# A change to a kernel

A Trainium2 kernel in raw Bass. Each change is traced through the code before it is run; then its result is given, and at the end why.

## The inputs

From the reference program:

~~~python
kernel_name = 'mk_gnn_resnorm_d2_gnn_r8_30dd6c'
~~~

The reference program's inputs, by name, type and shape:

~~~text
x: float32 [6250, 128]
src: int32 [106250]
dst: int32 [106250]
edge_attr_3: float32 [106250, 3]
edge_type_4: int32 [106250]
edge_weight: float32 [106250]
L0_gnn_W_up0: float32 [32, 32]
L0_gnn_W_up1: float32 [32, 32]
L0_gnn_mlp_w0: float32 [8, 64]
L0_gnn_mlp_b0: float32 [64]
L0_gnn_mlp_w1: float32 [64, 64]
L0_gnn_mlp_b1: float32 [64]
L0_gnn_mlp_w2: float32 [64, 128]
L0_gnn_mlp_b2: float32 [128]
L0_gnn_W_out0: float32 [64, 32]
L0_gnn_W_out1: float32 [64, 32]
L1_gnn_W1: float32 [4, 256, 128]
L1_gnn_b1: float32 [4, 128]
L1_gnn_W2: float32 [4, 128, 128]
L1_gnn_b2: float32 [4, 128]
L1_gnn_attn_w: float32 [4, 256]
L1_gnn_attn_b: float32 [4]
L1_gnn_w_ih: float32 [384, 128]
L1_gnn_w_hh: float32 [384, 128]
L1_gnn_b_ih: float32 [384]
L1_gnn_b_hh: float32 [384]
L1_gnn_ln_gamma: float32 [128]
L1_gnn_ln_beta: float32 [128]
~~~

## The kernel

This version passes the check below. Parts that the changes do not touch are left out, as marked.

~~~python
import concourse.bass as bass
from concourse import mybir
from concourse.alu_op_type import AluOpType as ALU
from contextlib import ExitStack
P = 128
N = 6250
E = 106250
H = 128
MUL = 32
NB = 8
T = 4
WIN = 32
TPS = 8
PPS = TPS // 2
SLOTS = 4
LEAD = 2
LEAD_LONG = 6
STEPS = -(-E // (P * TPS))
TILES = STEPS * TPS
LTILES = TILES + 2 * TPS
NT = -(-N // P)
NP = NT * P
NACC = NP + 16
# ... lines 24 to 26 left out
PW = H + 1
HID = 64
ECH = 16
SPC = STEPS // (ECH // 2)
HALF = P * TPS // 2
LN_EPS = 1e-5
OUT_OF_RANGE = 1024.0
# ... lines 34 to 39 stand in the diff
END = NT - UN * UNITS // P
LAG = 3
LOOPS = STEPS // SLOTS
# ... lines 43 to 48 left out
def spread(ap, at, n):
    ap = ap.unsqueeze(at)
    shape = list(ap.shape)
    shape[at] = n
    return ap.to_broadcast(shape)
# ... lines 54 to 60 left out
    def then(self, ins):
        self.eng.wait_ge(self.sem, self.did(ins))
# ... lines 63 to 73 left out
def build(nc, a, out):
    top = ExitStack()
    with top:
        m = Mem(nc, top)
        k = dict(
            acc=m.sb("acc", [P, T * NACC]),
            ident=m.sb("ident", [P, P]),
# ... lines 81 to 87 left out
            part=m.sb("part", [P, 1]),
            idx1=m.sb("idx1", [P, SLOTS, TPS], u32), idx_in1=m.sems("idx_in1", SLOTS),
        )
        dram = dict(
# ... lines 92 to 97 left out
            x1=nc.dram_tensor("x1_d", [NP, H], f32).ap(),
            x1_t=nc.dram_tensor("x1_t_d", [P, CHUNKS * CH * P], f32).ap(),
            p_tab=nc.dram_tensor("p_tab_d", [NP * T, PW], f32).ap(),
# ... lines 101 to 127 left out
def first_mlp(m):
    return dict(
        h1=m.sb("h1", [P, HALF]), h2=m.sb("h2", [P, HALF]),
        ps_h=m.ps("ps_h", [P, HALF]), ps_x=m.ps("ps_x", [P, 512]), ps_w=m.ps("ps_w", [P, 2, TPS, H]),
# ... lines 132 to 134 left out
def layer0_silu(e, w, mlp, layer, value):
    mm, ok = (mlp["h1_mm"], mlp["h1_ok"]) if layer == 1 else (mlp["h2_mm"], mlp["h2_ok"])
    e.wait_ge(mm, value)
    e.activation(mlp[f"h{layer}"][:], mlp["ps_h"][:], ACT.Silu, bias=w[f"b{layer - 1}"][:]).then_inc(ok, 1)
def layer0_second(e, w, mlp, value):
    e.wait_ge(mlp["h1_ok"], value)
    e.matmul(mlp["ps_h"][:], w["w1"][:], mlp["h1"][:], start=True, stop=True).then_inc(mlp["h2_mm"], 1)
def layer0_third(e, w, mlp, h, value):
    e.wait_ge(mlp["h2_ok"], value)
    layer0_mlp3(e, w, mlp["h2"], mlp["ps_w"][:, h]).then_inc(mlp["w_mm"], 1)
# ... lines 145 to 155 left out
def node_views(k, later):
    at = 2 * NACC0
    v = {}
    for name, n in (("sums", 2 * UN), ("x_in", UN), ("x1", UN), ("x1_t", UN), ("p_buf", 2 * T * PW), ("w_out", 2 * H), ("bias", T * PW // 2),
                    ("x_in_e", END * P), ("x1_e", END * P), ("x1_te", END * P), ("p_buf_e", END * T * PW)):
        v[name] = k["acc"][:, at:at + n]
        at = at + n
# ... lines 163 to 182 left out
    for part, tab in enumerate((w["w_p"], w["w_q"])):
# ... lines 184 to 192 left out
    for to, source in pairs:
# ... lines 194 to 201 left out
def prepare(nc, a, k, dram, w, mlp):
    with ExitStack() as ctx:
        m = Mem(nc, ctx)
        acc = k["acc"]
        cols = SPC * HALF
        at = 2 * NACC0
# ... lines 208 to 216 left out
        past = over[:, PPS:PPS + LTILES // 2]
        over_i, over_r, full_r = m.sb("over_i", [P, 1], i32), m.sb("over_r", [P, 1]), m.sb("full_r", [P, 1])
# ... lines 219 to 245 left out
        ps_b = [mlp["ps_h"], mlp["ps_x"], m.ps("ps_b", [P, HALF])]
# ... lines 247 to 254 left out
        len_ok, len_st, exp_ok, norm_ok, root_ok, hits_ok, count_ok, idx_ok = (m.sem(n) for n in (
# ... lines 256 to 259 left out
        with nc.Block(no_gpsimd_drain=True) as block:
            @block.sync
            def _(e):
# ... lines 263 to 290 left out
                e.dma_start(dram["emb"][STEPS], k["zero"][0:2 * NB, :]).then_inc(stored, 16)
                for n, span in enumerate(spans):
                    e.wait_ge(exp_ok, n + 1)
                    first, steps = span.start // HALF, (span.stop - span.start) // HALF
# ... lines 295 to 302 left out
            def _(e):
# ... lines 304 to 307 left out
                e.dma_start(w_up[0:MUL, 0:MUL], a["W_up0"]).then_inc(ld_up, 16)
# ... lines 309 to 321 left out
                def square(s):
# ... lines 323 to 325 left out
                    e.activation(emb[:, s * HALF:(s + 1) * HALF], ps_b[s % BANKS][:], ACT.Square, bias=centre[:],
                                 scale=float(NB - 1)).then_inc(s_own, 1)
                in_order(node_rows, square)
                e.wait_ge(norm_ok, 1)
                e.activation(norm2[:], norm2[:], ACT.Sqrt).then_inc(root_ok, 1)
# ... lines 331 to 387 left out
            def _(e):
                own = Own(e, v_own)
                e.memset(acc[:, scratch:at], 0.0)
                e.wait_ge(ld_len, 16)
                own.then(e.tensor_scalar(beyond, length, 1.0, OUT_OF_RANGE, ALU.is_gt, ALU.mult))
                e.scalar_tensor_tensor(length, length, 0.0, beyond, ALU.max, ALU.add).then_inc(len_ok, 1)
                e.wait_ge(g_own, 8)
                own.then(e.tensor_scalar(centre_i[:], centre_i[:], NB - 1, None, ALU.bitwise_and))
# ... lines 396 to 402 stand in the diff
                e.wait_ge(ld_dst, 16 * 2)
                own.did(e.tensor_copy(dstf[:], dst_i[:]))
# ... lines 405 to 411 stand in the diff
                                        spread(of_step, 2, TPS), ALU.subtract))
                own.then(e.tensor_tensor(k["dloc"][:].rearrange(pairs, t=2), dstf[:].rearrange(pairs, t=2),
                                         spread(startf[:], 2, 2), ALU.subtract))
                e.wait_ge(ld_vec, 16)
                own.then(e.tensor_tensor(vec2, vec, vec, ALU.mult))
# ... lines 417 to 423 left out
                    own.then(e.tensor_scalar(b2_of[:, r:r + 1], k["part"][0:3, :], float(r), None, ALU.is_equal))
# ... lines 425 to 429 left out
                e.wait_ge(root_ok, 1)
# ... lines 431 to 459 left out
            def _(e):
# ... lines 461 to 478 left out
                def first(j):
# ... lines 480 to 505 left out
def gather_loop(e, idx, idx_in, table, buf, landed, used, gate, first=0):
# ... lines 507 to 520 left out
    for bank in range(2):
        e.matmul(ps_w[:, 4 * bank:4 * bank + 4, :], w["ones"][:], w["b2"][:], start=True, stop=False)
    for t in range(PPS):
        last = e.matmul(ps_w[:, 2 * t:2 * t + 2, :], h2[:, t * P:(t + 1) * P], w["w2"][:], start=False,
                        stop=t % 2 == 1)
    return last
class Messages:
    def __init__(self, m, tag):
        self.msg = m.sb("msg" + tag, [P, 2, TPS * H])
        self.ws = m.sb("ws" + tag, [P, TPS, MUL])
        self.vy = m.sb("vy" + tag, [P, TPS, 3, MUL])
        self.cols = [self.msg[:, b, :].rearrange("p (t i m) -> p t i m", t=TPS, m=MUL) for b in range(2)]
    def ws_product(self, e, wt, s):
        return e.tensor_tensor(self.ws[:], wt[:, :, 1, :], s, ALU.mult)
    def vy_product(self, e, v, y):
        return e.tensor_tensor(self.vy[:], v, spread(y, 3, MUL), ALU.mult)
    def w0_product(self, e, wt, s):
        return e.tensor_tensor(self.cols[0][:, :, 3, :], wt[:, :, 0, :], s, ALU.mult)
    def w2_product(self, e, wt, v):
        return e.tensor_tensor(self.cols[0][:, :, 0:3, :], spread(wt[:, :, 2, :], 2, 3), v, ALU.mult)
    def dot_sum(self, e, c):
# ... lines 542 to 547 stand in the diff
        return last
    def tile(self, t, b):
        return self.msg[:, b, t * H:(t + 1) * H]
def edges0(nc, a, k, dram, w, later, v, mlp):
    with ExitStack() as ctx:
# ... lines 553 to 557 left out
        stats, mv, rstd = m.sb("stats0", [P, END, 6]), m.sb("mv0", [P, END, 2]), m.sb("rstd0", [P, END])
        row_of = m.sb("row_of", [3, 3])
        ps_h, ps_x, ps_w = (mlp[n] for n in ("ps_h", "ps_x", "ps_w"))
        ps_a = m.ps("ps_a", [P, 2, 4, P])
        emb_in = m.sems("emb_in", 2)
        h1_mm, h2_ok, w_mm = (mlp[n] for n in ("h1_mm", "h2_ok", "w_mm"))
        used, gate, half_ok, plain_ok, ws_ok, y_ok, own, sum_mm, acc_own = (
            m.sem(n) for n in ("used", "gate0", "half_ok", "plain_ok", "ws_ok", "y_ok", "own0", "sum_mm", "acc_own"))
        later_ld, iota_ok, w_ok, w_own, sums_ok = (m.sem(n) for n in ("later_ld", "iota_ok", "w_ok", "w_own0",
                                                                                "sums_ok0"))
        o_mm, x_ld, x_used, own_x, gate_x, var_ok, root_ok, x1_ok, t_mm, t_ok, p_mm, p_even, p_odd = (
            m.sem(n + "_0") for n in ("o_mm", "x_ld", "x_used", "own_x", "gate_x", "var_ok", "root_ok", "x1_ok",
                                      "t_mm", "t_ok", "p_mm", "p_even", "p_odd"))
        x1_st, xt_st, p_st, pad_st = (m.sem(n + "_0") for n in ("x1_st", "xt_st", "p_st", "pad_st"))
        IOTA, OWN_X, HW = 3, 3, 2 * PW
        src_v = a["src"].bitcast(u32)
        x_g = a["x"].rearrange("(t p) f -> p t f", p=P)
        x1_g = dram["x1"].rearrange("(t p) f -> p t f", p=P)
# ... lines 576 to 584 stand in the diff
                def load_idx(j, u):
                    e.dma_start(idx[:, u, :], src_v[:, bass.ds(j * TPS, TPS)]).then_inc(idx_in[u], 16)
                def load_emb(j, h):
# ... lines 588 to 590 left out
                def load_x(g):
                    e.wait_ge(x_used, g + 1)
                    e.sem_inc(gate_x, 1)
                    e.dma_start(v["x_in"], x_g[:, bass.ds(g * UB, UB), :]).then_inc(x_ld, 16)
                def store_tables(g):
                    e.wait_ge(p_even, g * 2 + 2)
                    e.sem_inc(gate_x, 1)
                    e.wait_ge(p_odd, g * 2 + 3)
                    e.sem_inc(gate_x, 1)
                    e.dma_start(p_g[:, bass.ds(g * UB, UB), :], v["p_buf"]).then_inc(p_st, 16)
                def store_x1(g):
                    e.wait_ge(x1_ok, g + 1)
                    e.sem_inc(gate_x, 1)
                    e.dma_start(x1_g[:, bass.ds(g * UB, UB), :], v["x1"]).then_inc(x1_st, 16)
                def store_x1_t(g):
                    e.wait_ge(t_ok, g + 1)
                    e.sem_inc(gate_x, 1)
                    e.dma_start(dram["x1_t"][:, bass.ds(g * UN, UN)], v["x1_t"]).then_inc(xt_st, 16)
# ... lines 609 to 633 left out
                e.dma_start(dram["x1_t"][:, NP:], k["zero"][:, 0:CHUNKS * CH * P - NP]).then_inc(pad_st, 16)
# ... lines 635 to 643 left out
                steps(LAG, True, False)
                with e.Fori(LAG + 1, LOOPS - 1) as i:
                    steps(i, True, True)
# ... lines 647 to 666 stand in the diff
                e.sem_inc(gate, 1)
                gather_step(e, idx, dram["node0"], gx, landed, SLOTS - 1)
                gather_loop(e, idx, idx_in, dram["node0"], gx, landed, used, gate, first=1)
            @block.scalar
            def _(e):
                def components(j, h, tiles):
                    for t in tiles:
                        last = msgs[h].by_component(e, t, w["y"][:, bass.ds(j * TPS + t, 1), :]
                                                    .rearrange("p t c -> p (t c)"))
                    return last
# ... lines 677 to 682 left out
                def copy_sums(g, added):
                    e.wait_ge(acc_own, added + 2)
                    e.wait_ge(o_mm, g + 1)
                    e.sem_inc(gate_x, 1)
                    e.activation(v["sums"], acc[:, :, bass.ds(g * UN, UN)], ACT.Copy).then_inc(sums_ok, 1)
                def clear_sums(g):
                    e.wait_ge(sums_ok, g + 1)
# ... lines 690 to 721 stand in the diff
                        if not unit:
                            clear_high(j)
                        if unit and u == 0:
# ... lines 725 to 732 stand in the diff
                steps(LAG, True, False)
# ... lines 734 to 746 stand in the diff
                    e.wait_ge(emb_in[h], emb_value)
                    e.matmul(ps_h[:], w["w0"][:], emb[:, h, :], start=True, stop=True).then_inc(h1_mm, 1)
                def sums(h, b):
                    for t in range(TPS):
                        last = e.matmul(ps_a[:, h, b, :], msgs[h].tile(t, b), hot[:, h, t, :], start=t == 0,
                                        stop=t == TPS - 1)
                    return last
                def node_sums(sums, to):
                    for b in range(2):
                        last = e.matmul(to, sums[:, b, :], v["w_out"][:, b, :], start=b == 0, stop=b == 1)
                    return last
                def half_table(to, nodes, b):
                    some = slice(b * HW, (b + 1) * HW)
                    e.matmul(to[:, 0:HW], w["ones"][:], v["bias"][:, some], start=True, stop=False)
                    e.matmul(to[:, 0:HW], nodes, v["w_p"][:, some], start=False, stop=True).then_inc(p_mm, 1)
                def nodes_out(g):
                    e.wait_ge(sums_ok, g + 1)
                    e.wait_ge(p_odd, g * 2 + 1)
                    for t in range(UB):
                        last = node_sums(v["sums"][:, :, t * P:(t + 1) * P], ps_x[:, t * P:(t + 1) * P])
                    last.then_inc(o_mm, 1)
                def nodes_t(g):
                    e.wait_ge(x1_ok, g + 1)
                    for t in range(UB):
                        last = e.transpose(ps_x[:, t * P:(t + 1) * P], v["x1"][:, t, :], k["ident"][:])
                    last.then_inc(t_mm, 1)
                def table(g, t, b):
                    if b == 1:
                        e.wait_ge(p_even, g * 2 + (t + 1))
                    elif t == 1:
                        e.wait_ge(p_odd, g * 2 + 2)
# ... lines 778 to 783 stand in the diff
                        e.wait_ge(half_ok, j + 1)
                        e.wait_ge(acc_own, j + 1)
                        sums(h, 0)
                        e.wait_ge(plain_ok, j + 1)
                        if not last or u < SLOTS - 1:
                            layer0_third(e, w, mlp, 1 - h, j + 2)
                        if before and u == 0:
# ... lines 791 to 797 stand in the diff
                        e.wait_ge(plain_ok, j + 2)
                        e.wait_ge(y_ok, j + 1)
                        sums(h, 1).then_inc(sum_mm, 1)
                        if unit and u == 0:
# ... lines 802 to 808 stand in the diff
                            first(1 - h, i * (16 * SLOTS // 2) + 16 * (u // 2 + 1))
                e.sem_inc(acc_own, 1)
                e.sem_inc(plain_ok, 1)
                e.sem_inc(p_odd, 1)
                e.sem_inc(o_mm, 1)
                with e.Fori(0, LAG) as i:
                    steps(i, False, False)
                e.wait_ge(w_ok, 1)
                steps(LAG, True, False)
# ... lines 818 to 837 stand in the diff
                def one_hot(j, h):
                    e.tensor_tensor(hot[:, h], spread(ps_a[:, h, IOTA, :], 1, TPS),
                                    spread(w["dloc"][:, bass.ds(j * TPS, TPS)], 2, P), ALU.is_equal)
                def add(j, h):
                    e.load([reg], k["start"][0:1, bass.ds(j * PPS, 1)])
                    at = acc[:, :, bass.ds(e.snap(reg, min_val=0, max_val=N), P)]
# ... lines 844 to 879 stand in the diff
                    e.wait_ge(later_ld, 16 * N_LATER)
                    own_w.did(e.tensor_copy(v["bias_f"][:, :, H], later["att_b"][:]))
                    own_w.then(e.memset(w_out, 0.0))
                    for c in range(3):
                        rows, cols = slice(MUL * c, MUL * (c + 1)), slice(MUL + c, MUL + c + 3 * (MUL - 1) + 1, 3)
                        e.tensor_copy(w_out[rows, 0, cols], later["out_a"][rows, :])
                        e.tensor_copy(w_out[rows, 1, cols], later["out_b"][rows, :])
# ... lines 887 to 891 left out
                    for r in range(3):
                        own_w.then(e.tensor_scalar(row_of[:, r:r + 1], k["part"][0:3, :], float(r), None, ALU.is_equal))
                    whole = v["bias_f"].rearrange("p t n -> p (t n)")
                    split3(e, own_w, whole, *(v["parts"][:, r, :] for r in range(3)), whole)
                    own_w.then(e.tensor_scalar(v["bias"], v["parts"][:, 0, :], row_of[:, 0:1], None, ALU.mult))
                    for r in range(1, 3):
                        last = e.scalar_tensor_tensor(v["bias"], v["parts"][:, r, :], row_of[:, r:r + 1], v["bias"],
# ... lines 899 to 905 stand in the diff
                    e.wait_ge(landed[u], i * (16 * TPS) + 16 * TPS)
                    mine.vy_product(e, vec, y).then_inc(own, 1)
                    e.wait_ge(w_mm, j + 1)
# ... lines 909 to 914 stand in the diff
                    e.sem_inc(used, 1)
                    if not first:
                        add(j - 1, 1 - h)
                    e.wait_ge(own, j * 3 + 2)
                    mine.dot_sum(e, 2).then_inc(own, 1)
                    e.wait_ge(own, j * 3 + 3)
                    mine.w3_product(e, wt).then_inc(plain_ok, 1)
                    if before and u == 0:
                        table_out(i - (LAG + 1), 1)
# ... lines 924 to 930 stand in the diff
                        one_hot(j + 1, 1 - h)
                e.sem_inc(used, SLOTS)
                e.tensor_copy(ps_a[:, :, IOTA, :], spread(k["iota"][:, 0:P], 1, 2)).then_inc(iota_ok, 1)
                e.wait_ge(iota_ok, 1)
                one_hot(0, 0)
                messages(0, 0, first=True)
                e.wait_ge(mlp["row_st"], 16)
                e.memset(k["acc"][:, KEY_AT:KEY_AT + TPS * P // 2], 0.0).then_inc(acc_own, 1)
                for u in range(1, SLOTS):
                    messages(0, u)
                with e.Fori(1, LAG) as i:
                    for u in range(SLOTS):
                        messages(i, u)
                weights()
                for u in range(SLOTS):
                    messages(LAG, u, unit=True)
# ... lines 947 to 958 stand in the diff
class Turns:
    def __init__(self, turn, gate):
# ... lines 961 to 963 left out
    def emit(self, e, name, plan, done=0, index=()):
        for x in plan:
            if isinstance(x[0], int):
# ... lines 967 to 970 left out
                done = done + count * size
            else:
                who, work = x
                if who == name:
                    e.wait_ge(self.turn, done + 1)
                    e.sem_inc(self.gate, 1)
                    work(e, index).then_inc(self.turn, 1)
                done = done + 1
def run_if_left(nc, k, m, layer, plan):
    turns = Turns(m.sem("turn"), m.sem("turn_gate"))
    with nc.Block(no_gpsimd_drain=True) as block:
        def part(name):
# ... lines 983 to 993 left out
def arrived(e, sem, value, turn_nop):
    e.wait_ge(sem, value)
    e.sem_inc(turn_nop, 1)
    return e.nop()
def gather_all(e, idx, table, buf, sem):
# ... lines 999 to 1001 left out
def leftover0(nc, a, k, dram, w, v):
    with ExitStack() as ctx:
# ... lines 1004 to 1008 left out
        ps_h, ps_w, ps_a = m.ps("ps_hl", [P, HALF]), m.ps("ps_wl", [P, TPS, H]), m.ps("ps_al", [P, 2, P])
        dst = m.sb("dst_l", [P, TPS], i32)
        x_row, x1_t, p_buf = m.sb("x_row_l", [P, H]), m.sb("x1_tl", [P, P]), m.sb("p_buf_l", [P, 1, T * PW])
        stats, mv, rstd = (m.sb(n + "_l", [P, c]) for n, c in (("stats", 6), ("mv", 2), ("rstd", 1)))
        ps_p, out_l = m.ps("ps_pl", [P, 2, 512]), m.sem("out_l")
        p_g = dram["p_tab"].rearrange("(t p y) f -> p t (y f)", p=P, y=T)
        in_l, gather_l, nop = m.sem("in_l"), m.sem("gather_l"), m.sem("nop_l")
        src_v = a["src"].bitcast(u32)
        acc = k["acc"][:, 0:2 * NACC0].rearrange("p (b n) -> p b n", b=2)
# ... lines 1018 to 1027 left out
        def messages(e, index):
            e.tensor_copy(at_node[:], dst[:])
            msgs.ws_product(e, wt, x[:, :, 0, :])
            msgs.w0_product(e, wt, x[:, :, 0, :])
            msgs.w2_product(e, wt, x[:, :, 1:4, :])
            return msgs.vy_product(e, x[:, :, 1:4, :], w["y"][:, bass.ds(index[0] * TPS, TPS), :])
# ... lines 1034 to 1046 left out
        def add(e, index):
            at = acc[:, :, bass.ds(index[1] * P, P)]
            e.tensor_scalar(at_node[:], at_node[:], float(P), None, ALU.subtract)
            return e.tensor_tensor(at, at, ps_a[:], ALU.add)
# ... lines 1051 to 1056 left out
        def node_sums(e, index):
            for b in range(2):
                last = e.matmul(ps_a[:, 0, :], v["sums"][:, b, 0:P], v["w_out"][:, b, :], start=b == 0, stop=b == 1)
            return last
        def root(e, index):
            e.preload_act_table(ACT.Sqrt)
            return e.activation(rstd[:], rstd[:], ACT.Sqrt)
# ... lines 1064 to 1069 left out
        def store(e, index):
            nodes = bass.ds(index[0] * P, P)
            e.dma_start(dram["x1"][nodes, :], x_row[:]).then_inc(out_l, 16)
            e.dma_start(dram["x1_t"][:, nodes], x1_t[:]).then_inc(out_l, 16)
            e.dma_start(p_g[:, bass.ds(index[0], 1), :], p_buf[:]).then_inc(out_l, 16)
# ... lines 1075 to 1106 left out
def leftover1(nc, a, k, dram, w, out):
    with ExitStack() as ctx:
# ... lines 1109 to 1118 left out
        acc = k["acc"][:].rearrange("p (t n) -> p t n", t=T)
        x_t, agg, gate_r, gate_z, cand, diff, x_row, row = (m.sb(n + "_r", [P, P]) for n in (
            "x_t", "agg", "gate_r", "gate_z", "cand", "diff", "x_row", "row"))
        b_rz, stats, mv, rstd = (m.sb(n + "_r", [P, c]) for n, c in (("b_rz", 2), ("stats", 6), ("mv", 2), ("rstd", 1)))
        def load(e, index):
            j, = index
            cols = bass.ds(j * TPS, TPS)
            e.dma_start(idx[:], dram["p_idx"][:, cols]).then_inc(in_r, 16)
            e.dma_start(idx_q[:], dram["q_idx"][:, cols]).then_inc(in_r, 16)
            e.dma_start(dst[:], a["dst"][:, cols]).then_inc(in_r, 16)
# ... lines 1129 to 1133 left out
        def add_rows(e, index):
            cols = bass.ds(index[0] * TPS, TPS)
# ... lines 1136 to 1156 left out
        def add(e, index):
            at = acc[:, :, bass.ds(index[1] * P, P)]
            at_s = k["acc_s"][0:T, bass.ds(index[1] * P, P)]
            e.tensor_scalar(at_node[:], at_node[:], float(P), None, ALU.subtract)
            e.tensor_tensor(at_s, at_s, ps_s[:], ALU.add)
            return e.tensor_tensor(at, at, ps_g[:].rearrange("p (t n) -> p t n", t=T), ALU.add)
        def load_nodes(e, index):
            nodes = bass.ds(index[0] * P, P)
            e.dma_start(x_t[:], dram["x1_t"][:, nodes]).then_inc(in_r, 16)
            e.dma_start(x_row[:], dram["x1"][nodes, :]).then_inc(in_r, 16)
            return arrived(e, in_r, index[0] * 32 + (STEPS * 48 + 32), nop)
        def node_sums(e, index):
            nodes = bass.ds(index[0] * P, P)
            for t in range(T):
                e.matmul(ps_g[:, 0:P], w["w2"][:, t, :], acc[:, t, nodes], start=t == 0, stop=False)
            return e.matmul(ps_g[:, 0:P], w["b2"][:], k["acc_s"][:, nodes], start=False, stop=True)
# ... lines 1173 to 1185 left out
        def root(e, index):
            e.preload_act_table(ACT.Sqrt)
            return e.activation(rstd[:], rstd[:], ACT.Sqrt)
# ... lines 1189 to 1227 left out
def norm_apply(e, x, out, mv, rstd, tiles):
    for t in range(tiles.start, tiles.stop):
        last = e.tensor_scalar(out[:, t, :], x[:, t, :], mv[:, t, 0:1], rstd[:, t:t + 1],
                               ALU.subtract, ALU.mult)
    return last
def edges1(nc, k, dram, later, nodes, out):
    with ExitStack() as ctx:
# ... lines 1235 to 1251 left out
        iota, part = ps_row[:, 2 * PPS * WIN:2 * PPS * WIN + P], ps_row[:, 3 * P:3 * P + 1]
        landed = m.sems("landed1", SLOTS)
        win_in, row_in = m.sems("win_in", 2), m.sems("row_in", 2)
        (used, gate, hot_ok, hx_ok, e_mm, pre_ok, score_ok, hid_ok, sc_ok, sum_mm, acc_own, score_own, zero_ok) = (
            m.sem(n + "_1") for n in ("used", "gate", "hot_ok", "hx_ok", "e_mm", "pre_ok", "score_ok", "hid_ok",
                                      "sc_ok", "sum_mm", "acc_own", "score_own", "zero_ok"))
# ... lines 1258 to 1272 left out
        stats, mv, rstd = m.sb("stats_v", [P, 2, 6]), m.sb("mv_v", [P, 2, 2]), m.sb("rstd_v", [P, 2])
# ... lines 1274 to 1279 left out
        acc = k["acc"][:].rearrange("p (t n) -> p t n", t=T)
        x1_g = dram["x1"].rearrange("(t p) f -> p t f", p=P)
# ... lines 1282 to 1286 left out
        with nc.Block(no_gpsimd_drain=True) as block:
# ... lines 1288 to 1296 left out
            def _(e):
                regs = start_registers(e, "window")
                def load_xq(c):
                    e.dma_start(xq[c % 2], dram["x1_t"][:, c * (CH * P):(c + 1) * (CH * P)]).then_inc(xq_ld[c % 2], 16)
# ... lines 1301 to 1346 left out
                def load_x_t(g, n):
                    e.wait_ge(xt_used, g + 1)
                    e.dma_start(x_t[:, 0:n], dram["x1_t"][:, bass.ds(g * UN, n)]).then_inc(xt_ld, 16)
                def load_x_row(g, n):
                    e.wait_ge(xr_used, g + 1)
                    e.dma_start(x_row[:, 0:n // P, :], x1_g[:, bass.ds(g * (UN // P), n // P), :]).then_inc(xr_ld, 16)
                def store(g, n):
                    e.wait_ge(y_ok, g + 1)
# ... lines 1355 to 1369 left out
                e.wait_ge(xt_ld, 16 * (UNITS + 2))
                e.wait_ge(xr_ld, 16 * (UNITS + 2))
                e.wait_ge(y_st, 16 * (UNITS + 3))
# ... lines 1373 to 1385 left out
            def _(e):
# ... lines 1387 to 1407 left out
                def root(g, c):
                    e.preload_act_table(ACT.Sqrt)
                    e.wait_ge(var_ok, g * 2 + (c + 1))
                    e.activation(rstd[:], rstd[:], ACT.Sqrt).then_inc(root_ok, 1)
                    e.preload_act_table(ACT.Sigmoid)
                def table_out(c, s):
                    to = first_buf[:, c * CH + s, :] if c < AHEAD else q_buf[:, s, :]
                    if c >= AHEAD:
                        e.wait_ge(q_st[s], (c - AHEAD) * 16 + 16)
                    for b in range(2):
                        e.wait_ge(q_mm, c * (2 * CH) + (2 * s + b + 1))
                        e.activation(to[:, b * (2 * PW):(b + 1) * (2 * PW)], ps_u[:, b, 0:2 * PW], ACT.Copy)\
                            .then_inc(q_ev, 1)
# ... lines 1421 to 1478 left out
            def _(e):
                def receivers(h, q):
                    mine = groups[q]
# ... lines 1482 to 1486 left out
                def node_sums(g, n, steps_done):
                    nodes = bass.ds(g * UN, n)
                    e.wait_ge(acc_own, steps_done * PPS + 1)
                    e.wait_ge(score_own, steps_done * PPS + 1)
                    e.wait_ge(cand_ok, g + 1)
                    for t in range(T):
                        e.matmul(ps_u[:, 0, 0:n], w2[:, t, :], acc[:, t, nodes], start=t == 0, stop=False)
                    e.matmul(ps_u[:, 0, 0:n], b2[:], k["acc_s"][:, nodes], start=False, stop=True).then_inc(a_mm, 1)
# ... lines 1495 to 1649 left out
                def normalise(g, n, c, by_pool):
                    e.wait_ge(root_ok, g * 2 + (c + 1))
                    if not by_pool:
                        e.reciprocal(rstd[:], rstd[:]).then_inc(rec_ok, 1)
                        e.wait_ge(rec_ok, g * 2 + (c + 1))
                    for b in range(n // P):
                        last = e.tensor_scalar(mid[:, b, :], mid[:, b, :], mv[:, b, 0:1], rstd[:, b:b + 1],
                                               ALU.subtract, ALU.mult)
                    return last
# ... lines 1659 to 1682 left out
                def residual(g, n, by_pool=False):
                    rows = mid[:, 0:n // P, :]
                    normalise(g, n, 0, by_pool).then_inc(own_n, 1)
                    e.wait_ge(own_n, g * OWN_N + 3)
                    e.tensor_tensor(rows, rows, spread(gamma[:], 1, n // P), ALU.mult).then_inc(own_n, 1)
                    e.wait_ge(xr_ld, g * 16 + 16)
                    e.wait_ge(own_n, g * OWN_N + 4)
                    e.tensor_tensor(rows, rows, x_row[:, 0:n // P, :], ALU.add).then_inc(xr_used, 1)
                    e.wait_ge(xr_used, g + 2)
                    e.tensor_tensor(rows, rows, spread(beta[:], 1, n // P), ALU.add).then_inc(res_ok, 1)
                    e.wait_ge(res_ok, g + 1)
                    moments(g, n, 4)
# ... lines 1695 to 1713 left out
                e.tensor_copy(part, k["part"][:]).then_inc(iota_ok, 1)
# ... lines 1715 to 1800 left out
~~~

## The check

Each version is built for the chip and then run in the instruction-level simulator with its race detector on. The run must end, and the outputs must be finite and agree with the reference within bounds. A version can fail by a data race, a semaphore race, a deadlock, NaN or inf, wrong values, a read of memory that it has not written, or a refusal by the build. The simulator fills memory that was never written with NaN and refuses most reads of bytes that still belong to an earlier tile.

## Change 1, to the kernel above

~~~diff
--- before.py
+++ after.py
@@ -34,6 +34,7 @@
 UN = 2 * P
 UNITS = 23
 LAST = UN * UNITS
+BOUND = (NT - 1) * P
 CH = 3
 CHUNKS = -(-NT // CH)
 AHEAD = CHUNKS - 3 * SLOTS
@@ -396,7 +397,7 @@
                 e.tensor_scalar(centre[:], centre_i[:], -1.0, None, ALU.mult).then_inc(centre_ok, 1)
                 own.then(e.tensor_scalar(over_i[:], over_i[:], P - SLOTS, None, ALU.bitwise_and))
                 own.then(e.tensor_scalar(over_r[:], over_i[:], float(UN // SLOTS), -2.0 * UN, ALU.mult, ALU.add))
-                own.then(e.tensor_scalar(over_r[:], over_r[:], float(LAST), None, ALU.min))
+                own.then(e.tensor_scalar(over_r[:], over_r[:], float(BOUND), None, ALU.min))
                 own.did(e.tensor_scalar(full_r[:], k["part"][:], float(CH * P), float(CH * P - WIN), ALU.mult, ALU.add))
                 own.did(e.memset(one[:], 1.0))
                 own.did(e.memset(w["ones"][:], 1.0))
@@ -405,7 +406,7 @@
                 own.then(e.tensor_copy(startf[:], start_i[:]))
                 pairs = "p (g t) -> p g t"
                 of_step = startf[:].rearrange("p (j q) -> p j q", q=PPS)[:, :, 0]
-                own.then(e.scalar_tensor_tensor(startf[:], past, float(LAST), startf[:], ALU.min, ALU.max))
+                own.then(e.scalar_tensor_tensor(startf[:], past, float(BOUND), startf[:], ALU.min, ALU.max))
                 own.then(e.tensor_tensor(startf[:], startf[:], hit[:, 0:LTILES // 2], ALU.min))
                 own.did(e.tensor_copy(k["start"][:], startf[0:1, :]))
                 own.did(e.tensor_tensor(w["dloc"][:].rearrange(pairs, t=TPS), dstf[:].rearrange(pairs, t=TPS),
@@ -542,6 +543,8 @@
         return e.tensor_tensor(self.vy[:, :, 0, :], self.vy[:, :, 0, :], self.vy[:, :, c, :], ALU.add)
     def w3_product(self, e, wt):
         return e.tensor_tensor(self.cols[1][:, :, 3, :], wt[:, :, 3, :], self.vy[:, :, 0, :], ALU.mult)
+    def all_components(self, e, y):
+        return e.tensor_tensor(self.cols[1][:, :, 0:3, :], spread(self.ws[:], 2, 3), spread(y, 3, MUL), ALU.mult)
     def by_component(self, e, tile, y):
         for c in range(3):
             last = e.activation(self.cols[1][:, tile, c, :], self.ws[:, tile, :], ACT.Copy, scale=y[:, c:c + 1])
@@ -576,9 +579,11 @@
         p_g = dram["p_tab"].rearrange("(t p y) f -> p t (y f)", p=P, y=T)
         acc = k["acc"][:, 0:2 * NACC0].rearrange("p (b n) -> p b n", b=2)
         UB = UN // P
-        ends = [ps_h[:], ps_w[:, 0, 4:8, :].rearrange("p t f -> p (t f)"), ps_x[:],
-                ps_w[:, 1, 4:8, :].rearrange("p t f -> p (t f)"), ps_w[:, 0, 0:4, :].rearrange("p t f -> p (t f)"),
-                ps_w[:, 1, 0:4, :].rearrange("p t f -> p (t f)")]
+        flat = "p t f -> p (t f)"
+        w_bank = [[ps_w[:, h, 4 * b:4 * b + 4, :].rearrange(flat) for b in range(2)] for h in range(2)]
+        unit_bank = [ps_x[:], w_bank[0][0], w_bank[0][1], ps_h[:]]
+        ends = [w_bank[0][0], w_bank[0][1], ps_h[:], w_bank[1][0], w_bank[1][1], ps_a[:, 1].rearrange(flat)]
+        TWO, ONE = slice(0, END - 1), slice(END - 1, END)
         with nc.Block(no_gpsimd_drain=True) as block:
             @block.sync
             def _(e):
@@ -647,20 +652,26 @@
                 e.dma_start(v["x_in_e"], x_g[:, NT - END:NT, :]).then_inc(pad_st, 16)
                 steps(LOOPS - 1, True, True, last=True)
                 store_tables(UNITS - 1)
-                e.wait_ge(x1_ok, UNITS + 1)
-                e.dma_start(x1_g[:, NT - END:NT, :], v["x1_e"]).then_inc(pad_st, 16)
-                e.wait_ge(t_ok, UNITS + 1)
-                e.dma_start(dram["x1_t"][:, LAST:NP], v["x1_te"]).then_inc(pad_st, 16)
-                for t in range(END):
-                    e.wait_ge(p_even, 2 * UNITS + 1 + t)
-                    e.wait_ge(p_odd, 2 * UNITS + 2 + t)
-                    e.dma_start(p_g[:, NT - END + t, :], v["p_buf_e"][:, t, :]).then_inc(pad_st, 16)
+                def store_end(part, tiles):
+                    columns = slice(tiles.start * P, tiles.stop * P)
+                    for t in range(tiles.start, tiles.stop):
+                        e.wait_ge(p_even, 2 * UNITS + 1 + t)
+                        e.wait_ge(p_odd, 2 * UNITS + 2 + t)
+                        e.dma_start(p_g[:, NT - END + t, :], v["p_buf_e"][:, t, :]).then_inc(pad_st, 16)
+                    e.wait_ge(x1_ok, UNITS + part + 1)
+                    e.dma_start(x1_g[:, NT - END + tiles.start:NT - END + tiles.stop, :], v["x1_e"][:, tiles, :])\
+                        .then_inc(pad_st, 16)
+                    e.wait_ge(t_ok, UNITS + part + 1)
+                    e.dma_start(dram["x1_t"][:, LAST + columns.start:LAST + columns.stop], v["x1_te"][:, columns])\
+                        .then_inc(pad_st, 16)
+                store_end(0, TWO)
+                store_end(1, ONE)
                 e.wait_ge(later_ld, 16 * N_LATER)
                 for h in range(2):
                     e.wait_ge(emb_in[h], 16 * (STEPS // 2 - 1))
                 for s in (x1_st, xt_st, p_st):
                     e.wait_ge(s, 16 * (UNITS + 1))
-                e.wait_ge(pad_st, 16 * (4 + END))
+                e.wait_ge(pad_st, 16 * (6 + END))
             @block.gpsimd
             def _(e):
                 e.wait_ge(idx_in[SLOTS - 1], 16)
@@ -690,32 +701,31 @@
                     e.sem_inc(gate_x, 1)
                     e.activation(acc[:, :, bass.ds(g * UN, UN)], k["zero"][:].rearrange("p (b n) -> p b n", b=2),
                                  ACT.Copy)
-                def root(value, n):
-                    e.preload_act_table(ACT.Sqrt)
+                def root(value, tiles):
                     e.wait_ge(var_ok, value)
-                    e.activation(rstd[:, 0:n], rstd[:, 0:n], ACT.Sqrt).then_inc(root_ok, 1)
+                    e.activation(rstd[:, tiles], rstd[:, tiles], ACT.Sqrt).then_inc(root_ok, 1)
                 def nodes_t(g):
                     e.wait_ge(t_mm, g + 1)
                     e.wait_ge(xt_st, g * 16 + 16)
                     e.activation(v["x1_t"], ps_x[:, 0:UN], ACT.Copy).then_inc(t_ok, 1)
-                def table_out(g, t):
+                def table_out(g, t, bank=ps_x[:]):
                     e.wait_ge(p_mm, g * 4 + (2 * t + 2))
                     if t == 0:
                         e.wait_ge(p_st, g * 16 + 16)
-                    e.activation(v["p_buf"][:, t, HW:2 * HW], ps_x[:, 0:HW], ACT.Copy).then_inc(p_odd, 1)
+                    e.activation(v["p_buf"][:, t, HW:2 * HW], bank[:, 0:HW], ACT.Copy).then_inc(p_odd, 1)
                 def steps(i, unit, before, last=False):
                     for u in range(SLOTS):
                         j, h = i * SLOTS + u, u % 2
-                        e.wait_ge(ws_ok, j + 1)
-                        components(j, h, range(0, TPS // 2))
                         if not last or u < SLOTS - 2:
+                            e.wait_ge(ws_ok, j + 1)
+                            components(j, h, range(0, TPS // 2))
                             layer0_silu(e, w, mlp, 1, j + 3)
-                        components(j, h, range(TPS // 2, TPS)).then_inc(y_ok, 1)
+                            components(j, h, range(TPS // 2, TPS)).then_inc(y_ok, 1)
                         if before and u == 0:
                             table_out(i - (LAG + 1), 1)
                         if unit and u == 2:
                             nodes_t(i - LAG)
-                        if unit and u == 3:
+                        if unit and u == 3 and not last:
                             table_out(i - LAG, 0)
                         if not last or u < SLOTS - 2:
                             layer0_silu(e, w, mlp, 2, j + 3)
@@ -725,8 +735,10 @@
                             copy_sums(i - LAG, i * SLOTS)
                         if unit and u == 1:
                             clear_sums(i - LAG)
-                            root(i - (LAG - 1), UB)
-                            e.preload_act_table(ACT.Silu)
+                            e.preload_act_table(ACT.Sqrt)
+                            root(i - (LAG - 1), slice(0, UB))
+                            if not last:
+                                e.preload_act_table(ACT.Silu)
                 e.preload_act_table(ACT.Silu)
                 with e.Fori(0, LAG) as i:
                     steps(i, False, False)
@@ -734,13 +746,22 @@
                 with e.Fori(LAG + 1, LOOPS - 1) as i:
                     steps(i, True, True)
                 steps(LOOPS - 1, True, True, last=True)
-                table_out(UNITS - 1, 1)
-                root(UNITS + 1, END)
-                e.wait_ge(t_mm, UNITS + 1)
-                e.activation(v["x1_te"], ps_w[:, 1, 0:END, :].rearrange("p t f -> p (t f)"), ACT.Copy).then_inc(t_ok, 1)
-                for t in range(END):
+                def end_copy(part, tiles):
+                    n = (tiles.stop - tiles.start) * P
+                    e.wait_ge(t_mm, UNITS + part + 1)
+                    e.activation(v["x1_te"][:, tiles.start * P:tiles.stop * P], ps_x[:, 0:n], ACT.Copy).then_inc(t_ok, 1)
+                def end_out(t):
                     e.wait_ge(p_mm, 4 * UNITS + 2 * t + 2)
                     e.activation(v["p_buf_e"][:, t, HW:2 * HW], ends[2 * t + 1][:, 0:HW], ACT.Copy).then_inc(p_odd, 1)
+                table_out(UNITS - 1, 0, unit_bank[1])
+                root(UNITS + 1, TWO)
+                table_out(UNITS - 1, 1, unit_bank[3])
+                end_copy(0, TWO)
+                root(UNITS + 2, ONE)
+                end_out(0)
+                end_copy(1, ONE)
+                end_out(1)
+                end_out(2)
             @block.tensor
             def _(e):
                 def first(h, emb_value):
@@ -778,6 +799,19 @@
                     else:
                         e.wait_ge(t_ok, g + 1)
                     half_table(ps_x, v["x1_t"][:, t * P:(t + 1) * P], b)
+                def end_sums(added, part, tiles):
+                    e.wait_ge(acc_own, added)
+                    for t in range(tiles.start, tiles.stop):
+                        last = node_sums(acc[:, :, LAST + t * P:LAST + (t + 1) * P], ps_a[:, 0, t - tiles.start, :])
+                    last.then_inc(o_mm, 1)
+                def end_turn(part, tiles):
+                    e.wait_ge(x1_ok, UNITS + part + 1)
+                    for t in range(tiles.start, tiles.stop):
+                        at = (t - tiles.start) * P
+                        last = e.transpose(ps_x[:, at:at + P], v["x1_e"][:, t, :], k["ident"][:])
+                    last.then_inc(t_mm, 1)
+                def end_half(n):
+                    half_table(ends[n], v["x1_te"][:, (n // 2) * P:(n // 2 + 1) * P], n % 2)
                 def steps(i, unit, before, last=False):
                     for u in range(SLOTS):
                         j, h = i * SLOTS + u, u % 2
@@ -791,7 +825,7 @@
                             table(i - (LAG + 1), 1, 1)
                         if unit and u == 2:
                             nodes_t(i - LAG)
-                        if unit and u == 3:
+                        if unit and u == 3 and not last:
                             table(i - LAG, 0, 1)
                         if not last or u < SLOTS - 2:
                             layer0_second(e, w, mlp, j + 3)
@@ -802,7 +836,11 @@
                             nodes_out(i - LAG)
                         if unit and u == 2:
                             table(i - LAG, 0, 0)
-                        if unit and u == 3:
+                        if unit and u == 2 and last:
+                            end_sums(STEPS + 1, 0, TWO)
+                            for n in range(1, 4):
+                                half_table(unit_bank[n], v["x1_t"][:, (n // 2) * P:(n // 2 + 1) * P], n % 2)
+                        if unit and u == 3 and not last:
                             table(i - LAG, 1, 0)
                         if not last or u < SLOTS - 3:
                             e.wait_ge(h2_ok, j + 3)
@@ -818,20 +856,18 @@
                 with e.Fori(LAG + 1, LOOPS - 1) as i:
                     steps(i, True, True)
                 steps(LOOPS - 1, True, True, last=True)
-                table(UNITS - 1, 1, 1)
-                e.wait_ge(acc_own, STEPS + 2)
-                for t in range(END):
-                    last = node_sums(acc[:, :, LAST + t * P:LAST + (t + 1) * P], ps_w[:, 0, t, :])
-                last.then_inc(o_mm, 1)
-                e.wait_ge(x1_ok, UNITS + 1)
-                for t in range(END):
-                    last = e.transpose(ps_w[:, 1, t, :], v["x1_e"][:, t, :], k["ident"][:])
-                last.then_inc(t_mm, 1)
+                end_sums(STEPS + 2, 1, ONE)
+                e.wait_ge(p_even, 2 * UNITS)
+                e.wait_ge(p_odd, 2 * UNITS + 1)
+                end_turn(0, TWO)
                 e.wait_ge(t_ok, UNITS + 1)
-                e.wait_ge(p_odd, 2 * UNITS + 1)
-                for t in range(END):
-                    for b in range(2):
-                        half_table(ends[2 * t + b], v["x1_te"][:, t * P:(t + 1) * P], b)
+                for n in range(3):
+                    end_half(n)
+                end_turn(1, ONE)
+                end_half(3)
+                e.wait_ge(t_ok, UNITS + 2)
+                for n in range(4, 6):
+                    end_half(n)
             @block.vector
             def _(e):
                 reg = e.alloc_register("sum0_start")
@@ -844,36 +880,36 @@
                     e.wait_ge(sum_mm, j + 1)
                     e.wait_ge(acc_own, j + 2)
                     e.tensor_tensor(at, at, ps_a[:, h, 0:2, :], ALU.add).then_inc(acc_own, 1)
-                def residual(x1, out, x_in, x_value, done, n):
+                def residual(x1, out, x_in, x_value, done, tiles):
                     e.wait_ge(o_mm, done + 2)
                     e.wait_ge(*x_value)
                     e.scalar_tensor_tensor(x1, out, 1.0 / ((2 * MUL) ** 0.5 * 16.0), x_in, ALU.mult, ALU.add)\
                         .then_inc(x_used, 1)
                     e.wait_ge(x_used, done + 2)
-                    for t in range(n):
-                        last = e.bn_stats(stats[:, t, :], x1[:, t, :])
+                    for t in range(tiles.start, tiles.stop):
+                        last = e.bn_stats(stats[:, t, :], x1[:, t - tiles.start, :])
                     last.then_inc(own_x, 1)
                     e.wait_ge(own_x, done * OWN_X + 1)
                     e.sem_inc(gate_x, 1)
-                    for t in range(n):
+                    for t in range(tiles.start, tiles.stop):
                         last = e.bn_aggr(mv[:, t, :], stats[:, t, :])
                     last.then_inc(own_x, 1)
                     e.wait_ge(own_x, done * OWN_X + 2)
-                    e.tensor_scalar(rstd[:, 0:n], mv[:, 0:n, 1], LN_EPS, None, ALU.add).then_inc(var_ok, 1)
-                def normalise(x1, done, n):
+                    e.tensor_scalar(rstd[:, tiles], mv[:, tiles, 1], LN_EPS, None, ALU.add).then_inc(var_ok, 1)
+                def normalise(x1, done, tiles):
                     e.wait_ge(root_ok, done + 1)
-                    e.reciprocal(rstd[:, 0:n], rstd[:, 0:n]).then_inc(own_x, 1)
+                    e.reciprocal(rstd[:, tiles], rstd[:, tiles]).then_inc(own_x, 1)
                     e.wait_ge(own_x, done * OWN_X + 3)
-                    norm_apply(e, x1, x1, mv, rstd, slice(0, n)).then_inc(x1_ok, 1)
+                    norm_apply(e, x1, x1, mv, rstd, tiles).then_inc(x1_ok, 1)
                 def unit_residual(g):
                     e.wait_ge(x1_st, g * 16 + 16)
                     residual(v["x1"], ps_x[:, 0:UN].rearrange("p (b f) -> p b f", f=H), v["x_in"], (x_ld, g * 16 + 16),
-                             g, UB)
-                def table_out(g, t):
+                             g, slice(0, UB))
+                def table_out(g, t, bank=ps_x[:]):
                     e.wait_ge(p_mm, g * 4 + (2 * t + 1))
                     if t == 0:
                         e.wait_ge(p_st, g * 16 + 16)
-                    e.tensor_copy(v["p_buf"][:, t, 0:HW], ps_x[:, 0:HW]).then_inc(p_even, 1)
+                    e.tensor_copy(v["p_buf"][:, t, 0:HW], bank[:, 0:HW]).then_inc(p_even, 1)
                 def weights():
                     w_out, w_p, w_q = v["w_out"], later["w_p"], later["w_q"]
                     own_w = Own(e, w_own)
@@ -899,7 +935,7 @@
                                                       ALU.mult, ALU.add)
                         own_w.then(last)
                     e.sem_inc(w_ok, 1)
-                def messages(i, u, first=False, unit=False, before=False, last=False):
+                def messages(i, u, first=False, unit=False, before=False, last=False, whole=False):
                     j, h = i * SLOTS + u, u % 2
                     wt, x, mine = tiles_of(ps_w[:, h]), tiles_of(gx[:, u]), msgs[h]
                     s, vec, y = x[:, :, 0, :], x[:, :, 1:4, :], w["y"][:, bass.ds(j * TPS, TPS), :]
@@ -909,6 +945,9 @@
                     mine.ws_product(e, wt, s).then_inc(ws_ok, 1)
                     mine.w0_product(e, wt, s)
                     mine.w2_product(e, wt, vec).then_inc(half_ok, 1)
+                    if whole:
+                        e.wait_ge(ws_ok, j + 1)
+                        mine.all_components(e, y).then_inc(y_ok, 1)
                     e.wait_ge(own, j * 3 + 1)
                     mine.dot_sum(e, 1).then_inc(own, 1)
                     e.wait_ge(half_ok, j + 1)
@@ -924,7 +963,7 @@
                     if unit and u == 1:
                         unit_residual(i - LAG)
                     if unit and u == 2:
-                        normalise(v["x1"], i - LAG, UB)
+                        normalise(v["x1"], i - LAG, slice(0, UB))
                     if unit and u == 3:
                         table_out(i - LAG, 0)
                     if not last:
@@ -947,12 +986,17 @@
                 with e.Fori(LAG + 1, LOOPS - 1) as i:
                     for u in range(SLOTS):
                         messages(i, u, unit=True, before=True)
-                for u in range(SLOTS):
-                    messages(LOOPS - 1, u, unit=True, before=True, last=u == SLOTS - 1)
+                for u in range(SLOTS - 1):
+                    messages(LOOPS - 1, u, unit=True, before=True, whole=u == SLOTS - 2)
+                add(STEPS - 2, 0)
+                table_out(UNITS - 1, 0)
+                residual(v["x1_e"][:, TWO, :], ps_a[:, 0, 0:END - 1, :], v["x_in_e"][:, TWO, :], (pad_st, 32), UNITS, TWO)
+                messages(LOOPS - 1, SLOTS - 1, first=True, last=True, whole=True)
+                table_out(UNITS - 1, 1, unit_bank[2])
+                normalise(v["x1_e"], UNITS, TWO)
                 add(STEPS - 1, 1)
-                table_out(UNITS - 1, 1)
-                residual(v["x1_e"], ps_w[:, 0, 0:END, :], v["x_in_e"], (pad_st, 32), UNITS, END)
-                normalise(v["x1_e"], UNITS, END)
+                residual(v["x1_e"][:, ONE, :], ps_a[:, 0, 0:1, :], v["x_in_e"][:, ONE, :], (pad_st, 32), UNITS + 1, ONE)
+                normalise(v["x1_e"], UNITS + 1, ONE)
                 for t in range(END):
                     e.wait_ge(p_mm, 4 * UNITS + 2 * t + 1)
                     e.tensor_copy(v["p_buf_e"][:, t, 0:HW], ends[2 * t][:, 0:HW]).then_inc(p_even, 1)
~~~

### Trace

1. Inventory, in the diff's order.
   - `BOUND = (NT - 1) * P` replaces `LAST` in two clamps: one of `over_r`, and one feeding `startf`, `k["start"]` and both dloc tables.
   - `all_components` is a new three-component product into `cols[1]`.
   - New bank lists: `w_bank`, `unit_bank`, `ends`; slices `TWO` and `ONE`.
   - Sync: `store_end` in two parts, with final `pad_st` at `16 * (6 + END)`.
   - Scalar: `root` and `table_out` take new arguments; in the last loop, `components` runs only for u < 2; the tail is split.
   - Tensor: `end_sums`, `end_turn`, `end_half`; the last unit's halves go to four banks.
   - Vector: `residual` and `normalise` take slices; `messages(..., whole=)` increments `y_ok`; the tail is reordered.

2. Constants. STEPS = 104, NT = 49, END = 3, LOOPS = 26, LAST = 5888, BOUND = 6144. The printed clamp gives 256·i − 512 for loop i. `past` is shifted by PPS, one step, so step 103 takes i = 26, which is 6144, and step 102 takes i = 25, which is 5888. Can the last add then touch tiles 46 and 47? If the unseen `hit` minimum does not lower the start, step 103 writes only from 6144, which is tile 48. 6144 + 128 = 6272 = NP. The lines forming `hit` are left out.

3. PSUM operands. `ps_h` and `ps_x` hold one bank each, `ps_w` four and `ps_a` two. `half_table` writes 258 fp32 columns, under the 512 of a bank. `end_sums` writes slots 0 and 1 of `ps_a` bank 0. The Trainium skill's PSUM page says a starting matmul clears bits over a bank, not data. The first slot's group is finished before the second starts, so its sum stands.

4. Reuse by `unit_bank`. At u = 2, j = 102, tensor has waited `plain_ok` ≥ 104, which is message 102's `w3_product`, the last read of `ps_w[:, 0]`. `ps_h` was last read by the second silu of step 103, whose `h2_ok` = 104 is waited in `layer0_third` at u = 2. Both banks are free.

5. `end_sums(105, 0, TWO)`: `acc_own` is 2 after setup and j + 3 after `add(j)`, so 105 means add(102) is done. Vector issues add(102) after message 102 and needs `sum_mm` ≥ 103, which tensor raises before `end_sums`. The order holds. Bank 0 is then read by the TWO residual. The ONE sums wait for `acc_own` ≥ 106, and add(103) follows that residual on vector.

6. Tail counts. `o_mm` starts at 1, so unit 22 gives 24, TWO 25 and ONE 26. Residual waits `done + 2` = 25 and 26. `var_ok` reaches 24 and 25, and the roots wait for 24 and 25. `p_odd` needs 47 = 1 + 46 after scalar's second `table_out`. `p_mm` for unit 22 runs 89 to 92, and the four copies wait for 89, 90, 91, 92. `pad_st`: the two earlier DMAs, 3 table rows and 2 × 2 others make 9 = 6 + END.

7. Is there a circular wait? Vector's add(102) needs tensor u = 2. Tensor u = 2 needs message 102's `y_ok`, `plain_ok` and `x1_ok`, all issued earlier on vector. `end_sums` needs add(102). Message 103 then feeds tensor u = 3. The ONE sums wait for add(103), issued after `normalise(TWO)`, whose root scalar reaches after `table_out(22, 0)` with `p_mm` = 90. No cycle is found.

8. End banks. `end_half(0..2)` reuse w0.0, w0.1 and `ps_h` after `p_even` ≥ 46 and `p_odd` ≥ 47, covering their readers. Halves 3 and 4 use `ps_w[:, 1]`, finished with message 103; half 5 uses `ps_a` bank 1, after add(103). `ps_x` is rewritten by the second transpose after `t_ok` ≥ 24. All closed.

9. `all_components` data. It writes `cols[1]` of `msgs[0]` at j = 102. The previous tensor reads, step 100, are covered by add(100) in message 101 waiting `sum_mm` ≥ 101. For j = 103, add(101) in message 102 covers step 101. `ws` is waited with `ws_ok` ≥ j + 1. The bytes are ordered.

10. `y_ok` itself. Until step 101 it is raised by scalar: `components(j, h, range(TPS // 2, TPS)).then_inc(y_ok, 1)`. From step 102 it is raised by vector: `mine.all_components(e, y).then_inc(y_ok, 1)`. Tensor waits `e.wait_ge(y_ok, j + 1)`, at j = 101 for 102. Is vector's increment for 102 ordered after scalar's for 101?

11. Before `all_components` of message 102, vector waits `landed[2]`, `w_mm` ≥ 103 and its own `ws_ok`. `w_mm` = 103 comes from `layer0_third` at tensor u = 1, which needs `h2_ok` ≥ 103, raised by scalar's second silu at u = 0. That third is issued before tensor's `layer0_second` of u = 1 and before its wait on `y_ok` ≥ 102.

12. Could message 101 supply the order? It runs add(100), needing `sum_mm` ≥ 101 and vector's own `acc_own` ≥ 102, and then `unit_residual(22)`, needing `o_mm` ≥ 24. That follows `copy_sums` at scalar u = 0. Neither reaches scalar's u = 1. The add(101) that would wait for sums of step 101 stands after `all_components` in message 102.

13. Scalar at u = 1 still has 24 activations and a silu before raising `y_ok`. With scalar at 101 increments (steps 0 to 100), vector's increment makes 102 and releases tensor's step-101 wait. `sums(1, 1)` would then read `msgs[1].cols[1]` while scalar is still writing tiles 4 to 7. Tensor's `h1_ok` ≥ 104 orders only the first silu, ahead of that second half. The wait is met by either engine's increment.

14. Weighing. The engines are independent except through semaphores, per the Trainium skill's architecture overview, so nothing else orders the two. The banks, counts and tail waits close. The shared `y_ok` is a wait that different increments can meet, independent of timing for a happens-before detector; wrong data in `cols[1]` would be its consequence. The forecast is a semaphore race in the last loop.

Verdict before the run: it fails with a semaphore race (chance of passing: 10 in 100).

### Result

The version failed with a semaphore race.

~~~text
SemaphoreRace: DVE (I-4538) increments semaphore 162:y_ok from 102 to 103 and is not ordered after PE (I-3603)'s wait for it >= 102, which can be met by Activation (I-2996) (incremented it to 102) and also by this update: on hardware the wait may pass after either.
~~~

## Why change 1 failed

Another version passed the same check. Against the failing version:

~~~diff
--- before.py
+++ after.py
@@ -830,7 +830,8 @@
                         if not last or u < SLOTS - 2:
                             layer0_second(e, w, mlp, j + 3)
                         e.wait_ge(plain_ok, j + 2)
-                        e.wait_ge(y_ok, j + 1)
+                        if not last or u < SLOTS - 2:
+                            e.wait_ge(y_ok, j + 1)
                         sums(h, 1).then_inc(sum_mm, 1)
                         if unit and u == 0:
                             nodes_out(i - LAG)
@@ -947,7 +948,7 @@
                     mine.w2_product(e, wt, vec).then_inc(half_ok, 1)
                     if whole:
                         e.wait_ge(ws_ok, j + 1)
-                        mine.all_components(e, y).then_inc(y_ok, 1)
+                        mine.all_components(e, y)
                     e.wait_ge(own, j * 3 + 1)
                     mine.dot_sum(e, 1).then_inc(own, 1)
                     e.wait_ge(half_ok, j + 1)
~~~

The deciding rule is in the message: an increment that could meet a wait in another's place must be ordered after that wait, or after the increments that the wait counted. In the starting kernel, scalar alone raised `y_ok`, through `components(j, h, range(TPS // 2, TPS)).then_inc(y_ok, 1)`. In the last loop the failing version keeps this for u < 2 and lets vector raise it in `mine.all_components(e, y).then_inc(y_ok, 1)`. Scalar's step 101 takes it from 101 to 102, vector's step 102 from 102 to 103. Tensor's `e.wait_ge(y_ok, j + 1)` at j = 101 asks for 102. Nothing orders vector's increment after that wait or after scalar's increment to 102: vector's message 102 needs `w_mm` and its own `ws_ok`, and `add(j - 1, 1 - h)` follows the product. Arriving early, vector's increment makes 102 itself.

The repair drops that `then_inc` and skips the wait for the last two steps, so scalar is again the only producer. This is a cure: `plain_ok` comes from `w3_product`, issued on vector after `all_components`, and tensor waits for `j + 2`. The Trainium skill's TensorE page calls VectorE's queue strict FIFO.

A chip could be harmed: tensor could read `msgs[1].cols[1]` before scalar finishes tiles 4 to 7 (not run). The message also says the wait may pass after either on hardware.

The trace in hindsight. Steps 10 to 13 decided it, and steps 10 and 13 name what the message names: scalar's increment for step 101, vector's increment for step 102, the wait for 102. Recounted: three components times eight tiles give 24 activations; `h1_ok` 104, `w_mm` 103 and `pad_st` 9 hold. Step 2 rested on the left-out lines forming `over` and `hit`; step 12's placing of `copy_sums` at u = 0 is borne out by the printed guard `if unit and u == 0:`. The passing version has the same banks, clamps and tail counts. No second fault was named.

To carry over. When a change moves the last few increments of a counting semaphore to another engine, check whether the new engine's first increment can arrive before the old engine's last and meet a wait meant for it.
